# A change to a kernel

A Trainium2 kernel in raw Bass. Each change is traced through the code before it is run; then its result is given, and at the end why.

## The inputs

From the reference program:

~~~python
kernel_name = 'mk_audio_tower_d2_tok_audfeat256_r4_43ecfc'
~~~

The reference program's inputs, by name, type and shape:

~~~text
x: float32 [32, 750, 64]
L0_tok_score_proj: float32 [64, 1]
L0_attn_ln_gamma: float32 [64]
L0_attn_ln_beta: float32 [64]
L0_attn_Wq: float32 [64, 64]
L0_attn_bq: float32 [64]
L0_attn_Wk: float32 [64, 64]
L0_attn_bk: float32 [64]
L0_attn_Wv: float32 [64, 64]
L0_attn_bv: float32 [64]
L0_attn_Wpos: float32 [64, 64]
L0_attn_u_bias: float32 [4, 16]
L0_attn_v_bias: float32 [4, 16]
L0_attn_Wout: float32 [64, 64]
L0_attn_bout: float32 [64]
L0_ffn_gate_w: float32 [64, 8]
L0_ffn_gate_b: float32 [8]
L0_ffn_W1: float32 [8, 64, 128]
L0_ffn_b1: float32 [8, 128]
L0_ffn_W2: float32 [8, 128, 64]
L0_ffn_b2: float32 [8, 64]
L1_attn_x_r: float32 [8, 2048, 64]
L1_attn_y: float32 [8, 2048, 64]
L1_attn_W_in: float32 [64, 64]
L1_attn_b_in: float32 [64]
L1_attn_W_slice: float32 [8, 64]
L1_attn_b_slice: float32 [64]
L1_attn_temperature: float32 [1, 8, 1, 1]
L1_attn_W_q: float32 [8, 8]
L1_attn_b_q: float32 [8]
L1_attn_W_k: float32 [8, 8]
L1_attn_b_k: float32 [8]
L1_attn_W_v: float32 [8, 8]
L1_attn_b_v: float32 [8]
L1_attn_W_out: float32 [64, 64]
L1_attn_b_out: float32 [64]
L1_ffn_hl_w: float32 [4, 16, 64]
L1_ffn_hl_b: float32 [4, 16]
L1_ffn_wq: float32 [4, 4, 16, 16]
L1_ffn_wk: float32 [4, 16, 16]
L1_ffn_wv: float32 [4, 16, 16]
L1_ffn_gate_w: float32 [4, 4, 64]
L1_ffn_gate_b: float32 [4, 4]
L1_ffn_ln_g: float32 [16]
L1_ffn_ln_b: float32 [16]
L1_ffn_fc1_w: float32 [16, 16]
L1_ffn_fc1_b: float32 [16]
L1_ffn_fc2_w: float32 [16, 16]
L1_ffn_fc2_b: float32 [16]
L1_ffn_fnorm_g: float32 [16]
L1_ffn_fnorm_b: float32 [16]
L1_ffn_fgate_w: float32 [4, 64]
~~~

## The kernel

This version passes the check below. Parts that the changes do not touch are left out, as marked.

~~~python
from contextlib import ExitStack
import numpy as np
import concourse.bass as bass
from concourse import mybir
F32 = mybir.dt.float32
BF16 = mybir.dt.bfloat16
ALU = mybir.AluOpType
ACT = mybir.ActivationFunctionType
AX = mybir.AxisListType.X
NB = 32
N_IN = 750
S = N_IN // 2
D = 64
TP = 125
CI = N_IN // TP
NT = S // TP
H0, DH = 4, 16
NE, DE = 8, 128
HS, DS, G = 8, 8, 64
PS = HS // 2
# ... lines 21 to 28 left out
class Pack:
    def __init__(self):
        self.parts, self.at, self.width = [], {}, 0
    def add(self, name, array):
        array = np.asarray(array)
        rows, shape = array.shape[0], array.shape[1:]
        cols = int(np.prod(shape))
        self.at[name] = (rows, self.width, shape)
        self.parts.append(array.reshape(rows, cols))
        self.width += cols
    def build(self, dtype):
        out = np.zeros((128, self.width), dtype)
        at = 0
        for part in self.parts:
            out[:part.shape[0], at:at + part.shape[1]] = part
            at += part.shape[1]
        return out
    def view(self, tile, name):
        rows, at, shape = self.at[name]
# ... lines 48 to 53 left out
def shape_constants():
# ... lines 55 to 72 left out
    last = np.zeros((TP, NT, H0))
# ... lines 74 to 77 left out
    tie = np.zeros((TP, CI, N_IN))
    for t in range(CI):
# ... lines 80 to 87 left out
    pick = np.zeros((96, H0, TP))
    for h in range(H0):
# ... lines 90 to 95 left out
    b.add("earlier", np.tile(np.tril(np.ones((NE, NE)), -1).reshape(1, NE * NE), (TP, 1)))
# ... lines 97 to 110 left out
def weight_layout(w):
# ... lines 112 to 127 left out
    for h in range(H0):
        at = 64 if h % 2 == 0 else 0
# ... lines 130 to 133 left out
    va = z(96, H0, 32)
    va[:, :, :DH] = wv.reshape(96, H0, DH)
# ... lines 136 to 140 left out
    qT = z(DH, H0, 66)
    qT[:, :, :D] = g["Wq"].reshape(D, H0, DH).transpose(2, 1, 0)
    qT[:, :, D] = g["bq"].reshape(H0, DH).T
    qT[:, :, D + 1] = g["v_bias"].T
    posT = g["Wpos"].reshape(D, H0, DH).transpose(2, 1, 0)
# ... lines 146 to 154 left out
    k.add("b2", np.tile(m["b2"], (3, 1)))
# ... lines 156 to 205 left out
    k.add("wposT_swap", posT.reshape(DH, H0, D // 2, 2)[..., ::-1].reshape(DH, H0, D))
# ... lines 207 to 209 left out
        self.sem, self.base, self.n = sem, 0, 0
    def up(self, instruction):
        instruction.then_inc(self.sem, 1)
        self.n += 1
    def wait(self, eng):
        eng.wait_ge(self.sem, self.base + self.n)
    def link(self, eng, instruction):
        self.up(instruction)
        self.wait(eng)
def wait(eng, sem, value):
    if not isinstance(value, int) or value > 0:
        eng.wait_ge(sem, value)
def rounds(eng, step, lags, tally, n, period=2):
    peel = lags + period
    peel += (n - peel) % period
    for t in range(peel):
        if t == peel - period:
            before = tally.n
        step(t, t % period)
    per = tally.n - before
# ... lines 230 to 240 left out
def alive(b, n):
    return not isinstance(b, int) or 0 <= b < n
class Core:
    def __init__(self, nc, ctx, packs, nb):
        self.nc, self.nb = nc, nb
        fpack, bpack, wpack = packs
        self.sb = lambda name, shape, dt=F32: ctx.enter_context(nc.sbuf_tensor(name, shape, dt))
        self.sem = lambda name: nc.alloc_semaphore(name=name)
# ... lines 249 to 254 left out
        self.bank = ctx.enter_context(nc.psum_tensor("psum", [128, 8, 512], F32))
        self.h = self.sb("h_all", [TP, nb, NT * D])
        self.half = self.sb("minus_half", [TP, 4 * NT])
def score_tokens(k, x_dram, fpack_dram, bpack_dram, wpack_dram, s_dram, t):
    nc, nb = k.nc, k.nb
    tiles = nb * CI
    chunk = 4 * CI if nb % 4 == 0 else CI
# ... lines 262 to 269 left out
    with ExitStack() as ctx:
        xs = ctx.enter_context(nc.sbuf_tensor("x_chunks", [TP, 2, chunk, D], F32))
        prod = ctx.enter_context(nc.sbuf_tensor("prod", [TP, chunk, D], F32))
# ... lines 273 to 290 left out
        def _(dve):
# ... lines 292 to 306 left out
            w = W("score_w").rearrange("p (o f) -> p o f", o=1).to_broadcast((TP, chunk, D))
# ... lines 308 to 324 left out
            own.link(dve, nc.vector.tensor_scalar(t.gate[:], t.gate[:], 1.0, None, ALU.add))
            own.link(dve, nc.vector.reciprocal(t.gate[:], t.gate[:]))
            dve.wait_ge(const_loaded, 32)
            for par in range(2):
                for h in range(H0):
# ... lines 330 to 332 left out
            for n in range(2):
                own.up(nc.vector.tensor_copy(t.RW[0:D + 2, n, :], k.bank[0:D + 2, 2 + n, 0:H0 * D]))
        @block.scalar
        def _(act):
            act.wait_ge(scored, 1)
            nc.scalar.activation(t.gate[:], t.score[:], ACT.Exp, scale=-1.0).then_inc(gate_exp, 1)
        @block.tensor
        def _(pe):
            pe.wait_ge(w_loaded, 16)
            for n, name in enumerate(("wposT", "wposT_swap")):
                for h in range(H0):
# ... lines 344 to 351 left out
class SelectAttend:
    def __init__(self, k, ctx):
        nb = k.nb
        sb = lambda name, shape, dt=F32: ctx.enter_context(k.nc.sbuf_tensor(name, shape, dt))
        self.x = sb("x_tokens", [TP, 2, CI, D])
        self.score = sb("score", [TP, nb * CI])
        self.gate = sb("gate", [TP, nb * CI])
        self.s_row = sb("s_row", [TP, 2, N_IN])
        self.s_loc = sb("s_loc", [TP, CI])
# ... lines 361 to 367 stand in the diff
        self.rstd = sb("rstd", [TP, NT])
        self.xn = sb("xn", [TP, NT, 128])
        self.xT = sb("xT", [96, 2, S + 1])
        self.RW = sb("RW", [96, 2, H0 * D])
        self.rot = sb("rot", [128, 4, S])
        self.Q = sb("Q", [128, 2 * H0, 2, S])
        self.K = sb("K", [128, 2, H0, S])
        self.q_tok = sb("q_tok", [TP, NT, D])
        self.v_aug = sb("v_aug", [TP, 2, NT, 128])
        self.v_next = sb("v_next", [TP, 2, NT, D])
        self.qk = sb("qk_next", [TP, NT, D])
        self.s_next = sb("s_next", [TP, NT, H0])
        self.mx = sb("mx", [TP, NT, H0])
# ... lines 381 to 387 stand in the diff
        self.ctx = sb("ctx", [TP, NT, 128])
        self.ctxT = sb("ctxT", [96, S])
    def Qb(self, par):
        return self.Q[:, par * H0:(par + 1) * H0]
def select_attend(k, t, x_dram, s_dram):
    nc, nb, F, B, W, bank = k.nc, k.nb, k.F, k.B, k.W, k.bank
    sem = lambda n: k.sem("a_" + n)
    row_loaded, x_loaded, ranked, hot_ready, gathered, h_copied = map(sem, ("row_loaded", "x_loaded", "ranked", "hot", "gathered", "h_copied"))
    var_ready, rstd_ready, xn_ready, x_turned, xT_ready = map(sem, ("var", "rstd", "xn", "x_turned", "xT"))
    pv_ready, pa_ready = sem("proj_for_dve"), sem("proj_for_act")
    pv_free, pa_free = sem("proj_by_dve"), sem("proj_by_act")
# ... lines 399 to 404 stand in the diff
    def q_unit(it):
        return ((0, 0, 0, TP * (it + 1)), (1, TP * it, TP * (it + 1), TP * (NT - it)))
    def k_unit(jt):
        return ((0, TP * jt, 0, TP * (NT - jt)), (1, 0, TP * (NT - jt), TP * (jt + 1)))
    def rows(h):
# ... lines 410 to 415 stand in the diff
            def step(b, par):
                if alive(b, nb):
                    wait(sp, ranked, (b - 1) * CI)
                    wait(sp, x_loaded, b * 16)
                    wait(sp, row_loaded, b * 16)
                    sp.dma_start(t.s_row[:, par, :], s_row_of(b)).then_inc(row_loaded, 16)
                    sp.dma_start(t.x[:, par], x_dram[bass.ds(b, 1)].rearrange("o (c p) f -> p (o c) f", p=TP)
                                 ).then_inc(x_loaded, 16)
            def s_row_of(b):
                flat = s_dram.rearrange("(b c) p -> b (c p)", c=CI)
                return flat[bass.ds(b, 1), :].to_broadcast((TP, N_IN))
            rounds(sp, step, 3, Tally(own_sp), nb)
        @block.tensor
        def _(pe):
            def project(b, par, third):
# ... lines 431 to 444 left out
                if third < 2:
                    cols = slice(third * 128, (third + 1) * 128)
                    fill(0, [(full(1), t.RW[:, 0, cols], x)])
                    fill(1, [(full(2), W("wck")[:, third, :], x)])
                    fill(0, [(full(0), t.RW[:, 1, cols], x)])
# ... lines 450 to 455 left out
            def scores_for_exp(b, par, n):
                jt, h = units[n]
                if n == 0:
                    pe.wait_ge(maxT_ready, b + 1)
                wait(pe, e_done, b * NU + n - 1)
                out = bank[0:TP, 4 + n % 2, :]
                key = t.K[0:rows(h), par, h, jt * TP:(jt + 1) * TP]
                for part, q0, c0, cols in k_unit(jt):
                    nc.tensor.matmul(out[:, c0:c0 + cols], key, t.Qb(par)[0:rows(h), h, part, q0:q0 + cols],
                                     start=part == 0, stop=False, skip_group_check=True)
                    nc.tensor.matmul(out[:, c0:c0 + cols], B("pick_head")[:, h, :], t.maxT[:, par, q0:q0 + cols],
                                     start=False, stop=False, skip_group_check=True)
                nc.tensor.matmul(out[:, 0:TP], B("ident_b")[0:TP, 0:TP], B("m_low_k"),
                                 start=False, stop=False, skip_group_check=True)
                w = TP if jt == 0 else 2 * TP
                nc.tensor.matmul(out[:, 4 * TP - w:4 * TP], B("ident_b")[0:TP, 0:TP], B("m_up_k")[:, 2 * TP - w:],
                                 start=False, stop=True, skip_group_check=True).then_inc(e_ready, 1)
            def scores_for_max(b, par, n):
                it, h = units[n]
                if n == 0:
                    pe.wait_ge(Q_rows, (b + 1) * 2)
                    pe.wait_ge(pa_free, b * 5 + 5)
                wait(pe, m_free, b * NU + n - 1)
                out = bank[0:TP, 6 + n % 2, :]
                for part, j0, c0, cols in q_unit(it):
                    nc.tensor.matmul(out[:, c0:c0 + cols], t.Qb(par)[0:rows(h), h, part, it * TP:(it + 1) * TP],
                                     t.K[0:rows(h), par, h, j0:j0 + cols],
                                     start=part == 0, stop=False, skip_group_check=True)
                nc.tensor.matmul(out[:, it * TP:(it + 1) * TP], B("ident_b")[0:TP, 0:TP], B("m_low_q"),
                                 start=False, stop=False, skip_group_check=True)
                w = TP if it == NT - 1 else 2 * TP
                c0 = TP * (it + 1)
                nc.tensor.matmul(out[:, c0:c0 + w], B("ident_b")[0:TP, 0:TP], B("m_up_q")[:, 0:w],
# ... lines 489 to 502 stand in the diff
                for it in range(NT):
                    last = nc.tensor.transpose(bank[0:TP, 3, it * 128:(it + 1) * 128],
                                               t.cT[:, it * TP:(it + 1) * TP], F("ident"))
                last.then_inc(ctx_turned, 1)
# ... lines 507 to 518 left out
            def turn_max(b):
                pe.wait_ge(neg_ready, b + 1)
                pe.wait_ge(pa_free, min(5 * b + 9, 5 * nb) if isinstance(b, int) else b * 5 + 9)
                for it in range(NT):
                    last = nc.tensor.matmul(bank[0:96, 2, it * TP:(it + 1) * TP], t.neg_max[:, it, :],
                                            B("ident_b")[0:TP, 0:TP], start=True, stop=True)
# ... lines 525 to 537 stand in the diff
                for it in range(NT):
                    last = nc.tensor.transpose(bank[:, 0, it * TP:(it + 1) * TP], t.xn[:, it, :],
                                               F("ident")[0:TP, 0:TP])
                last.then_inc(x_turned, 1)
            def step(r, par):
# ... lines 543 to 550 left out
                for n in range(NU):
# ... lines 552 to 559 left out
                if alive(b2, nb):
                    weigh_values(b2, par, NU - 2)
                    weigh_values(b2, par, NU - 1)
# ... lines 563 to 566 left out
        def _(dve):
            own = Tally(own_dve)
            def projections(b, par, third):
                n = b * 6
                if third < 2:
                    wait(dve, Q_rows, b * 2 + third)
# ... lines 573 to 588 left out
                own.link(dve, nc.vector.tensor_reduce(flat3(t.s_next[:]), t.qk[:].rearrange("p a (h d) -> p (a h) d", h=H0),
                                                      AX, ALU.add))
                own.up(nc.vector.tensor_tensor(t.s_next[:], t.s_next[:], F("no_next"), ALU.add))
            def maxima(b, n):
# ... lines 593 to 595 left out
                dve.wait_ge(m_ready, b * NU + n + 1)
                nc.vector.tensor_reduce(t.mx[:, it, h:h + 1], bank[0:TP, 6 + n % 2, 0:4 * TP], AX,
                                        ALU.max).then_inc(m_free, 1)
            def negate_max(b):
                dve.wait_ge(m_free, (b + 1) * NU)
                own.link(dve, nc.vector.tensor_tensor(t.mx[:], t.mx[:], t.s_next[:], ALU.max))
                wait(dve, neg_turned, b)
                nc.vector.tensor_scalar(t.neg_max[:, :, 0:H0], t.mx[:], -1.0, None, ALU.mult).then_inc(neg_ready, 1)
                dve.wait_ge(neg_ready, b + 1)
                nc.vector.tensor_tensor(t.s_next[:], t.s_next[:], t.neg_max[:, :, 0:H0], ALU.add).then_inc(snext_ready, 1)
            def take(b, par):
# ... lines 607 to 615 stand in the diff
                wait(dve, ranked, b * CI + c)
                nc.vector.scalar_tensor_tensor(t.counted[:], t.s_row[:, par, :], t.s_loc[:, c:c + 1], B("tie")[:, c, :],
                                               ALU.subtract, ALU.is_ge,
                                               accum_out=t.rank[:, c:c + 1]).then_inc(ranked, 1)
            def one_hot(b):
                wait(dve, gathered, b)
                dve.wait_ge(ranked, (b + 1) * CI)
                for c in range(CI):
                    last = nc.vector.tensor_scalar(t.hot[:, c, :], F("iota"), t.rank[:, c:c + 1], None, ALU.is_equal)
                last.then_inc(hot_ready, 1)
            def divide(b, par):
                dve.wait_ge(enext_ready, b + 1)
                e = t.e_next[:, par, :]
                wide = lambda v: v.rearrange("p (a o) -> p a o", o=1).to_broadcast((TP, NT * H0, DH))
                own.up(nc.vector.tensor_tensor(t.e_v[:], t.v_next[:, par].rearrange("p a (h d) -> p (a h) d", h=H0),
# ... lines 631 to 639 left out
                for it in range(NT):
                    heads = slice(it * H0, (it + 1) * H0)
                    last = nc.vector.tensor_tensor(t.ctx[:, it, 0:D].rearrange("p (h d) -> p h d", h=H0), t.e_v[:, heads, :],
                                                   den[:, heads].rearrange("p (h o) -> p h o", o=1)
                                                   .to_broadcast((TP, H0, DH)), ALU.mult)
# ... lines 645 to 661 left out
            def normalise(b):
# ... lines 663 to 665 left out
                for it in range(NT):
                    last = nc.vector.tensor_scalar(t.xn[:, it, 0:D], t.h_new[:, it * D:(it + 1) * D],
                                                   t.mv[:, it, 0:1], t.rstd[:, it:it + 1], ALU.subtract, ALU.mult)
                last.then_inc(xn_ready, 1)
            def step(r, par):
# ... lines 671 to 680 left out
                for n in range(NU):
                    if alive(b1, nb):
                        maxima(b1, n)
                    if alive(r, nb):
                        if n < CI:
                            count(r, par, n)
                        if n == CI:
                            one_hot(r)
# ... lines 689 to 696 left out
        def _(act):
            def projections(b, par, third):
                n = b * 5
                if third == 0:
                    wait(act, e_ready, (b - 1) * NU)
                if third < 2:
                    for i in range(2):
                        act.wait_ge(pa_ready, n + 2 * third + i + 1)
                        for h in (2 * third, 2 * third + 1):
                            at = D if h % 2 == 0 else 0
                            src = bank[at:at + 32, 2, 0:S]
                            if i == 0:
                                last = nc.scalar.copy(t.K[at:at + 32, par, h, :], src)
                            else:
                                last = nc.scalar.copy(t.Qb(par)[at:at + 32, h, :, :],
                                                      src.rearrange("p (o q) -> p o q", o=1).to_broadcast((32, 2, S)))
# ... lines 713 to 727 stand in the diff
                act.wait_ge(ctxT_turned, b + 1)
                wait(act, out_ready, b)
                nc.scalar.copy(t.ctxT[0:D, :], bank[0:D, 3, 0:S]).then_inc(ctxT_ready, 1)
            def keep_max(b, par):
                act.wait_ge(neg_turned, b + 1)
                wait(act, e_ready, (b - 1) * NU)
                nc.scalar.copy(t.maxT[:, par, :], bank[0:96, 2, 0:S]).then_inc(maxT_ready, 1)
            def weigh_next(b, par):
                act.wait_ge(snext_ready, b + 1)
# ... lines 737 to 742 stand in the diff
                nc.scalar.activation(t.xT[0:D, par, 0:S], bank[0:D, 0, 0:S], ACT.Identity, bias=W("beta"),
                                     scale=W("gamma")).then_inc(xT_ready, 1)
            def step(r, par):
                b1, b2, b3 = r - 1, r - 2, r - 3
                if alive(b3, nb):
                    keep_context(b3)
                for third in range(3):
                    if alive(b1, nb):
                        projections(b1, 1 - par, third)
                    if third == 0 and alive(b2, nb):
                        weigh_next(b2, par)
                    if third == 1:
                        if alive(b3, nb):
# ... lines 756 to 764 stand in the diff
        @block.gpsimd
        def _(pool):
            own = Tally(own_pool)
            def rotations(b, par):
                wait(pool, e_ready, (b - 1) * NU)
                for p in range(2):
                    pool.wait_ge(pv_free, b * 6 + 2 * p + 2)
                    for h in (2 * p, 2 * p + 1):
                        at = 0 if h % 2 == 0 else D
                        for part, cols in ((0, S), (1, S - 1)):
                            a = t.rot[at:at + D, 2 * part, 0:cols]
# ... lines 776 to 781 stand in the diff
                own.link(pool, nc.gpsimd.tensor_tensor(t.rstd[:], t.rstd[:], F("eps_eps")[:, 0:NT], ALU.add))
                nc.gpsimd.tensor_tensor(t.rstd[:], t.rstd[:], k.half[:, 0:NT], ALU.pow).then_inc(rstd_ready, 1)
            def step(r, par):
# ... lines 785 to 790 stand in the diff
    def __init__(self, k, ctx, phase, bank=0, slots=2):
        nc = k.nc
        self.bank = k.bank[:, bank]
        sb = lambda name, shape, dt=F32: ctx.enter_context(nc.sbuf_tensor(phase + name, shape, dt))
        sem = lambda n: k.sem(phase + n)
# ... lines 796 to 811 left out
        for it in range(NT):
# ... lines 813 to 816 left out
        for it in range(NT):
# ... lines 818 to 825 left out
    def apply(self, dve, b):
# ... lines 827 to 830 left out
        for it in range(NT):
            last = nc.vector.tensor_scalar(self.xn[:, it, 0:D], self.h[:, it * D:(it + 1) * D], self.mv[:, it, 0:1],
                                           self.rstd[:, it:it + 1], ALU.subtract, ALU.mult)
# ... lines 834 to 837 left out
        for it in range(NT):
# ... lines 839 to 841 left out
    def keep(self, act, b, par, users):
# ... lines 843 to 846 left out
        nc.scalar.copy(self.xT[0:D, par, :], self.bank[0:D, 0:S]).then_inc(self.kept, 1)
def experts(k):
    nc, nb, F, B, W, bank = k.nc, k.nb, k.F, k.B, k.W, k.bank
    with ExitStack() as ctx:
        sb = lambda name, shape, dt=F32: ctx.enter_context(nc.sbuf_tensor("x_" + name, shape, dt))
        sem = lambda n: k.sem("x_" + n)
# ... lines 853 to 855 left out
        ahead, same = sb("ahead", [TP, NT, NE, NE], BF16), sb("same", [TP, NT, NE, NE], BF16)
# ... lines 857 to 865 left out
        own_x = [Tally(sem("own" + n)) for n in ("pe", "act", "pool")]
# ... lines 867 to 869 left out
        def _(pe):
            pe.wait_ge(cleared, 1)
            def up(b, par, e):
                n = b * NE + e
                if e == 0:
                    pe.wait_ge(cw_kept, b + 1)
                wait(pe, gelu_done, n - 1)
                nc.tensor.matmul(bank[:, 2 + e % 2, 0:S], W("w1")[:, e, :], norm.xT[:, par, :], start=True,
                                 stop=True).then_inc(hid_ready, 1)
                wait(pe, weighed, n - 1)
                nc.tensor.matmul(bank[:, 4 + e % 2, 0:S], B("pick_expert")[:, e, :], partsT[:, par, :], start=True,
                                 stop=True).then_inc(spread, 1)
            def go_down(b, e):
# ... lines 883 to 887 left out
                nc.tensor.matmul(bank[at:at + D, 6, 0:S], W("w2")[:, e, :], hidw[:, e % 2, :], start=e < 2,
                                 stop=e >= NE - 2, skip_group_check=True).then_inc(down, 1)
            def gate(b, par):
# ... lines 891 to 902 left out
            def finish(b, par):
                pe.wait_ge(y_kept, b + 1)
                wait(pe, added, b)
                for it in range(NT):
                    cols = slice(it * TP, (it + 1) * TP)
                    nc.tensor.matmul(bank[0:TP, 7, it * D:(it + 1) * D], yT[:, cols], F("two_halves"), start=True,
                                     stop=False, skip_group_check=True)
                    last = nc.tensor.matmul(bank[0:TP, 7, it * D:(it + 1) * D], partsTf[:, par, cols], W("b2"),
                                            start=False, stop=True, skip_group_check=True)
                last.then_inc(out_ready, 1)
            def step(r, par):
                b1, b2, b3 = r - 1, r - 2, r - 3
                for e in range(NE):
# ... lines 916 to 921 left out
                    if alive(r, nb):
# ... lines 923 to 925 left out
                        if e == 4:
                            gate(r, par)
                    if alive(b1, nb) and e == 7:
                        pe.wait_ge(norm.kept, min(r + 1, nb) if isinstance(r, int) else r + 1)
# ... lines 930 to 934 left out
        def _(act):
# ... lines 936 to 940 left out
            def keep_weights(b, par):
                act.wait_ge(cw_turned, b + 1)
                wait(act, spread, (b - 2) * NE)
                nc.scalar.copy(partsT[0:3 * NE, par, :], bank[0:3 * NE, 0, 0:S])
                wait(act, out_ready, b - 2)
                nc.scalar.copy(partsTf[:, par, :], bank[0:3 * NE, 0, 0:S]).then_inc(cw_kept, 1)
            def step(r, par):
# ... lines 948 to 955 left out
                if alive(b2, nb):
                    act.wait_ge(down, b2 * NE + NE)
                    wait(act, out_ready, b2)
                    nc.scalar.copy(yT[:], bank[:, 6, 0:S]).then_inc(y_kept, 1)
            rounds(act, step, 2, own_x[1], nb, 3)
        @block.vector
        def _(dve):
# ... lines 963 to 973 left out
            over_e = lambda a: a.rearrange("p (t o) -> p t o", o=1).to_broadcast((TP, NT, NE))
            def shift(b):
# ... lines 976 to 979 left out
                nc.vector.tensor_tensor(v3(shifted[:]), v3(lg), over_e(top[:]), ALU.subtract).then_inc(shift_ready, 1)
            CHOOSE = 3
            def choose(b, third):
                if third == 0:
# ... lines 984 to 987 left out
                    other = prob[:].rearrange("p (t o e) -> p t o e", t=NT, o=1).to_broadcast((TP, NT, NE, NE))
                    mine = prob[:].rearrange("p (t e o) -> p t e o", t=NT, o=1).to_broadcast((TP, NT, NE, NE))
                    own.up(nc.vector.tensor_tensor(same[:], other, mine, ALU.is_equal))
                    own.up(nc.vector.tensor_tensor(ahead[:], other, mine, ALU.is_gt))
                if third == 1:
                    own.wait(dve)
                    early = B("earlier").rearrange("p (o e) -> p o e", o=1).to_broadcast((TP, NT, NE * NE))
# ... lines 995 to 998 left out
                if third == 2:
# ... lines 1000 to 1004 left out
                    own.link(dve, nc.vector.tensor_tensor(rest[:], cw[:], parts[:, :, 0:NE], ALU.subtract))
                    own.link(dve, nc.vector.tensor_copy(parts[:, :, NE:2 * NE], rest[:]))
                    nc.vector.tensor_tensor(parts[:, :, 2 * NE:], rest[:], parts[:, :, NE:2 * NE],
                                            ALU.subtract).then_inc(cw_ready, 1)
# ... lines 1009 to 1037 left out
def slices(k):
    nc, nb, F, W, bank = k.nc, k.nb, k.F, k.W, k.bank
    R = HS * DS1
    with ExitStack() as ctx:
        sb = lambda name, shape, dt=F32: ctx.enter_context(nc.sbuf_tensor("s_" + name, shape, dt))
        sem = lambda n: k.sem("s_" + n)
# ... lines 1044 to 1046 left out
        E, ET = sb("E", [TP, NT, HS * G]), sb("ET", [128, 2, PS, S])
# ... lines 1048 to 1062 left out
        own_x = [Tally(sem("own" + n)) for n in ("pe", "act", "pool")]
# ... lines 1064 to 1066 left out
        def _(pe):
# ... lines 1068 to 1084 left out
            def turn_weights(b, p):
                pe.wait_ge(e_done, b + 1)
                wait(pe, eT_done, b * PS + p - 1)
                for it in range(NT):
                    last = nc.tensor.transpose(bank[:, 6 + p % 2, it * TP:(it + 1) * TP], E[:, it, p * 128:(p + 1) * 128],
                                               F("ident")[0:TP, 0:TP])
                last.then_inc(g_ready, 1)
            def gather_slices(b):
                pe.wait_ge(tin_ready, b + 1)
                flat = tin[:].rearrange("p (t h) d -> p t (h d)", t=NT)
                for p in range(PS):
                    for it in range(NT):
                        last = nc.tensor.matmul(bank[:, 1, p * 2 * DS1:(p + 1) * 2 * DS1],
                                                E[:, it, p * 128:(p + 1) * 128],
# ... lines 1099 to 1126 left out
            def spread(b, par):
                pe.wait_ge(OB_ready, b + 1)
                for p in range(PS):
                    last = nc.tensor.matmul(bank[32 * p:32 * p + 32, 0, 0:S], OB[:, p, :], ET[:, par, p, :], start=True,
                                            stop=True, skip_group_check=True)
# ... lines 1132 to 1138 left out
            def project_out(b):
                pe.wait_ge(att_ready, b + 1)
                for it in range(NT):
                    out = bank[0:TP, 0, it * D:(it + 1) * D]
                    nc.tensor.matmul(out, attT[:, it * TP:(it + 1) * TP], W("w_out_s"), start=True, stop=False,
                                     skip_group_check=True)
                    last = nc.tensor.matmul(out, norm.xT[D:D + 1, 0, it * TP:(it + 1) * TP], W("b_out_s")[D:D + 1, :],
                                            start=False, stop=True, skip_group_check=True)
                last.then_inc(res_ready, 1)
            def step(r, par):
                b1, b2, b3 = r - 1, r - 2, r - 3
                one_, two, three = alive(b1, nb), alive(b2, nb), alive(b3, nb)
                if three:
                    pe.wait_ge(norm.kept, min(r, nb) if isinstance(r, int) else r)
                    pe.wait_ge(rT_kept, min(r - 1, nb) if isinstance(r, int) else r - 1)
# ... lines 1154 to 1182 left out
        def _(act):
            def exps(b):
                act.wait_ge(sh_ready, (b + 1) * NT)
                wait(act, sl_ready, b)
                nc.scalar.activation(E[:], shifted[:], ACT.Exp).then_inc(e_done, 1)
            def keep_weights(b, par, p):
                act.wait_ge(g_ready, b * PS + p + 1)
                wait(act, out_ready, b - 1)
                nc.scalar.copy(ET[:, par, p, :], bank[:, 6 + p % 2, 0:S]).then_inc(eT_done, 1)
            def keep_projected(b):
                act.wait_ge(kqv_ready, b + 1)
                wait(act, o_ready, b)
                nc.scalar.copy(kq[:], bank[0:R, 5, 0:128])
                nc.scalar.copy(vals[:], bank[:, 5, 128:128 + PS * DS]).then_inc(kq_kept, 1)
            def attention_exps(b):
                act.wait_ge(shA_ready, b + 1)
                wait(act, OB_ready, b)
                for hh in range(2):
                    rows = slice(hh * G, (hh + 1) * G)
                    last = nc.scalar.activation(EA[rows, :, rows], shA[rows], ACT.Exp)
                last.then_inc(eA_done, 1)
            def step(r, par):
# ... lines 1205 to 1214 left out
                if two:
                    act.wait_ge(eA_turned, b2 + 1)
                    wait(act, o_ready, b2)
                    nc.scalar.copy(EAT[:], bank[:, 5, :]).then_inc(eAT_kept, 1)
                if one_:
# ... lines 1220 to 1223 left out
                    nc.scalar.copy(rT[:, 1 - par, :], bank[:, 0, 0:S]).then_inc(rT_kept, 1)
# ... lines 1225 to 1228 left out
        def _(dve):
# ... lines 1230 to 1243 left out
            own.up(nc.vector.tensor_tensor(WL[0:D + 1].rearrange("p (h g) -> p h g", h=HS),
                                           bank[0:D + 1, 6, :].rearrange("p (h g) -> p h g", h=HS),
                                           rtemp[0:D + 1].rearrange("p (h o) -> p h o", o=1)
                                           .to_broadcast((D + 1, HS, G)), ALU.mult))
            nc.vector.tensor_tensor(MB[:], bank[0:R, 7, 0:R], F("slice_block"), ALU.mult).then_inc(folded_kept, 1)
            nc.vector.memset(norm.carry[:], 0.0).then_inc(set_up, 1)
            def less_max(b, it):
# ... lines 1251 to 1255 left out
                nc.vector.tensor_tensor(by_head(shifted[:, it, :]), by_head(bank[0:TP, 2 + it, :]),
                                        own_top.rearrange("p (h o) -> p h o", o=1).to_broadcast((TP, HS, G)),
                                        ALU.subtract).then_inc(sh_ready, 1)
            def divide(b):
                dve.wait_ge(e_done, b + 1)
                own.link(dve, nc.vector.tensor_reduce(sumv[:], E[:].rearrange("p t (h g) -> p (t h) g", h=HS), AX, ALU.add))
# ... lines 1262 to 1266 left out
                nc.vector.tensor_tensor(tin[:, :, 0:DS], bank[0:TP, 1, 0:NT * D].rearrange("p (a d) -> p a d", d=DS),
                                        r.to_broadcast((TP, NT * HS, DS)), ALU.mult)
                nc.vector.tensor_copy(tin[:, :, DS:DS1], r).then_inc(tin_ready, 1)
                wait(dve, r_turned, b)
                for it in range(NT):
                    last = nc.vector.tensor_copy(
                        rwide[:, it, :].rearrange("p (q c) -> p q c", q=PS)[:, :, 0:2 * DS].rearrange("p q (h d) -> p q h d", h=2),
                        rsum[:, it * HS:(it + 1) * HS].rearrange("p (q h o) -> p q h o", q=PS, o=1)
                        .to_broadcast((TP, PS, 2, DS)))
                last.then_inc(rwide_ready, 1)
            def slice_tokens(b):
# ... lines 1278 to 1285 left out
                for hh in range(2):
                    rows, cols = slice(hh * G, (hh + 1) * G), slice(hh * DS1, hh * DS1 + DS)
                    last = nc.vector.tensor_tensor(owned[rows, :, cols], sl[rows, :, cols],
                                                   rnorm[rows, :].rearrange("p (a o) -> p a o", o=1)
                                                   .to_broadcast((G, PS, DS)), ALU.mult)
                last.then_inc(tok_ready, 1)
            def turned_tokens(b):
# ... lines 1293 to 1300 left out
                nc.vector.tensor_tensor(keys[:], F("own_pair"), bothT[:].rearrange("p (o g) -> p o g", o=1)
                                        .to_broadcast((R, PS, G)), ALU.mult).then_inc(keys_ready, 1)
            def shift(b):
# ... lines 1304 to 1307 left out
                nc.vector.tensor_tensor(shA[:], sc, topA[:].rearrange("p (a o) -> p a o", o=1)
                                        .to_broadcast((128, PS, G)), ALU.subtract).then_inc(shA_ready, 1)
            def attended(b):
# ... lines 1311 to 1316 left out
                for hh in range(2):
                    rows = slice(hh * G, (hh + 1) * G)
                    last = nc.vector.tensor_tensor(OB[rows, :, hh * DS:(hh + 1) * DS], o[rows],
                                                   sumA[rows, :].rearrange("p (a o) -> p a o", o=1)
                                                   .to_broadcast((G, PS, DS)), ALU.mult)
# ... lines 1322 to 1365 left out
    nc, W, bank = k.nc, k.W, k.bank
# ... lines 1367 to 1398 left out
def query_experts(k, res, qk_dram, out):
    nc, nb, F, B, W, bank = k.nc, k.nb, k.F, k.B, k.W, k.bank
    units = [(0, (h,), 3 * TP) for h in range(HE)] + [(1, (0, 1), 2 * TP), (1, (2, 3), 2 * TP), (2, (0, 1, 2, 3), TP)]
    UE = len(units)
    LAG = 4
    NU = EE * UE
# ... lines 1405 to 1407 left out
    with ExitStack() as ctx:
        sb = lambda name, shape, dt=F32: ctx.enter_context(nc.sbuf_tensor("qe_" + name, shape, dt))
        sem = lambda n: k.sem("q_" + n)
# ... lines 1411 to 1416 left out
        v_aug, nz = sb("v_aug", [TP, 3, NT, 128]), sb("nz", [128, 3, S])
        top, neg, maxT = sb("top", [TP, NT, QE]), sb("neg", [TP, NT, QE], BF16), sb("maxT", [QE, S], BF16)
        E, cT = sb("E", [TP, 4, 512]), sb("cT", [128, EE, S])
# ... lines 1420 to 1445 left out
        own_x = [Tally(sem("own" + n)) for n in ("pe", "act", "sp")]
        block = ctx.enter_context(nc.Block())
        steps = {i * (NU + LAG) // 30: i for i in range(30)}
# ... lines 1449 to 1451 left out
        def _(sp):
            rows_of = qk_dram.rearrange("(a d) p i s -> p d a i s", d=DH2)
            keys_of = qk_dram.rearrange("(h a d) p i s -> a p i d h s", a=2, d=DH2)
            def stack(b, par):
                wait(sp, e_ready, (b - 2) * NU)
# ... lines 1457 to 1465 left out
            def step(r, par):
# ... lines 1467 to 1469 left out
                if alive(b, nb):
                    sp.wait_ge(h_ready, (b + 1) * 16)
                    wait(sp, stored, b * 16)
                    sp.dma_start(out[bass.ds(b, 1)].rearrange("o (c p) f -> p (o c) f", p=TP),
# ... lines 1474 to 1477 left out
        def _(pe):
# ... lines 1479 to 1499 left out
            def mask(out, heads, cols, at, name):
                out = out[:, 0:len(heads) * cols].rearrange("p (i c) -> p i c", c=cols)[:, :, at:at + TP]
                rhs = B(name).rearrange("p (o c) -> p o c", o=1).to_broadcast((TP, len(heads), TP))
                return nc.tensor.matmul(out, B("ident_b")[0:TP, 0:TP], rhs, start=False, stop=True, skip_group_check=True)
            def scores_for_max(b, par, n):
                e, u = divmod(n, UE)
                back, heads, cols = units[u]
                it = NT - 1 - back
                out = bank[0:TP, 6 + n % 2, :]
                wait(pe, m_read, b * NU + n - 1)
                for i, h in enumerate(heads):
                    nc.tensor.matmul(out[:, i * cols:(i + 1) * cols], Q[0:RS, par, h * EE + e, it * TP:(it + 1) * TP],
                                     K[0:RS, par, h, 0:cols], start=i == 0, stop=False, skip_group_check=True)
                mask(out, heads, cols, cols - TP, "m_low_q").then_inc(m_ready, 1)
            def scores_for_exp(b, par, n):
                e, u = divmod(n, UE)
                jt, heads, cols = units[u]
# ... lines 1517 to 1519 left out
                wait(pe, e_done, b * NU + n - 1)
# ... lines 1521 to 1523 left out
                mask(out, heads, cols, 0, "m_low_k").then_inc(e_ready, 1)
            def weigh_values(b, par, n):
                e, u = divmod(n, UE)
                jt, heads, cols = units[u]
                pe.wait_ge(e_done, b * NU + n + 1)
# ... lines 1529 to 1535 left out
            def turn_max(b):
                pe.wait_ge(neg_ready, b + 1)
                pe.wait_ge(nz_done, min(b + 2, nb) if isinstance(b, int) else b + 2)
# ... lines 1539 to 1606 left out
        def _(act):
            def first_part(b, i):
                act.wait_ge(p_ready, b * (NP + 1) + i + 1)
                if i == 0:
                    wait(act, parts_stored, b * 16)
                nc.scalar.copy(parts[:, 0, i, :], bank[:, 1, 0:S]).then_inc(hi_done, 1)
            def keep_values(b, par):
                act.wait_ge(p_ready, (b + 1) * (NP + 1))
                wait(act, v_done, (b - 2) * NU)
                nc.scalar.copy(flat3(v_aug[:, par]), bank[0:TP, 1, 0:NT * 128]).then_inc(v_kept, 1)
            def exponentials(b, n):
                _, heads, cols = units[n % UE]
                act.wait_ge(e_ready, b * NU + n + 1)
                wait(act, v_done, b * NU + n - 3)
                used = slice(0, len(heads) * cols)
                nc.scalar.activation(E[:, n % 4, used], bank[0:TP, 4 + n % 2, used], ACT.Exp).then_inc(e_done, 1)
            def tail(b, n):
# ... lines 1624 to 1629 left out
                if n == 4:
                    act.wait_ge(g_ready, b + 1)
                    nc.scalar.activation(flat3(gex[:]), flat3(gl[:]), ACT.Exp).then_inc(gex_done, 1)
# ... lines 1633 to 1635 left out
                if n == 14:
                    act.wait_ge(fx_turned, b + 1)
                    wait(act, h1T_ready, b)
                    nc.scalar.copy(fxT[0:D, :], bank[0:D, 3, 0:S]).then_inc(fxT_kept, 1)
# ... lines 1640 to 1642 left out
                if n == 25:
                    act.wait_ge(fo_turned, b + 1)
                    wait(act, fl_ready, b)
                    nc.scalar.copy(foT[:], bank[0:D, 3, 0:S]).then_inc(foT_kept, 1)
                if n == 27:
                    act.wait_ge(fs_ready, b + 1)
                    nc.scalar.activation(fl[:], fl[:], ACT.Exp).then_inc(fex_done, 1)
            def step(r, par):
                b1, b2, b3 = r - 1, r - 2, r - 3
                for n in range(NU + LAG):
                    if alive(b2, nb):
                        if n == 1:
                            act.wait_ge(neg_turned, b2 + 1)
                            wait(act, max_stacked, b2 * 16)
                            nc.scalar.copy(maxT[:], bank[0:QE, 1, 0:S]).then_inc(maxT_kept, 1)
# ... lines 1658 to 1674 left out
        def _(dve):
# ... lines 1676 to 1697 left out
            def maxima(b, n):
                e, u = divmod(n, UE)
                back, heads, cols = units[u]
# ... lines 1701 to 1703 left out
                dve.wait_ge(m_ready, b * NU + n + 1)
# ... lines 1705 to 1707 left out
            def negate_max(b):
                dve.wait_ge(m_read, (b + 1) * NU)
# ... lines 1710 to 1726 left out
            def tail(b, par, n):
# ... lines 1728 to 1735 left out
                if n == 4:
# ... lines 1737 to 1741 left out
                    nc.vector.tensor_tensor(heads, heads, gtop[:].rearrange("p (a o) -> p a o", o=1)
                                            .to_broadcast((TP, NT * HE, EE)), ALU.subtract).then_inc(g_ready, 1)
# ... lines 1744 to 1787 left out
                if n == 27:
# ... lines 1789 to 1791 left out
                    nc.vector.tensor_tensor(fl[:].rearrange("p (t h) -> p t h", t=NT), lg,
                                            fs[:].rearrange("p (t o) -> p t o", o=1).to_broadcast((TP, NT, HE)),
                                            ALU.subtract).then_inc(fs_ready, 1)
# ... lines 1795 to 1811 left out
            def leave_rest(b, i):
                dve.wait_ge(hi_done, b * NP + i + 1)
                wait(dve, parts_done, (b - 1) * NP + i + 1)
                nc.vector.tensor_tensor(rest[:, i, :], bank[:, 1, 0:S], parts[:, 0, i, :],
                                        ALU.subtract).then_inc(rest_ready, 1)
# ... lines 1817 to 1841 left out
            def keep_context(b, par, e):
                dve.wait_ge(v_done, b * NU + UE * (e + 1))
# ... lines 1844 to 1847 left out
        def _(pool):
            own = Tally(own_pool)
            def other_parts(b, i):
                pool.wait_ge(rest_ready, b * NP + i + 1)
                own.link(pool, nc.gpsimd.tensor_tensor(parts[:, 1, i, :], rest[:, i, :], zeros[:], ALU.add))
                nc.gpsimd.tensor_tensor(parts[:, 2, i, :], rest[:, i, :], parts[:, 1, i, :],
                                        ALU.subtract).then_inc(parts_done, 1)
# ... lines 1855 to 1903 left out
    nb = x.shape[0]
# ... lines 1905 to 1910 left out
~~~

## The check

Each version is built for the chip and then run in the instruction-level simulator with its race detector on. The run must end, and the outputs must be finite and agree with the reference within bounds. A version can fail by a data race, a semaphore race, a deadlock, NaN or inf, wrong values, a read of memory that it has not written, or a refusal by the build. The simulator fills memory that was never written with NaN and refuses most reads of bytes that still belong to an earlier tile.

## Change 1, to the kernel above

~~~diff
--- before.py
+++ after.py
@@ -361,7 +361,9 @@
         self.xg = sb("x_gated", [TP, CI, D])
         self.counted = sb("counted", [TP, N_IN], BF16)
         self.rank = sb("rank", [TP, CI])
-        self.hot = sb("one_hot", [TP, CI, S])
+        self.hot = sb("one_hot", [TP, CI, S], BF16)
+        self.x3 = sb("x_three", [TP, CI, 3, D], BF16)
+        self.x_rest = sb("x_left", [TP, CI, D])
         self.h_new = sb("h_new", [TP, NT * D])
         self.stats = sb("stats", [TP, NT, 6])
         self.mv = sb("mean_var", [TP, NT, 2])
@@ -381,7 +383,7 @@
         self.neg_max = sb("neg_max", [TP, NT, 96], BF16)
         self.maxT = sb("maxT", [96, 2, S], BF16)
         self.e_next = sb("e_next", [TP, 2, NT * H0])
-        self.E = sb("E", [TP, 4, 4 * TP])
+        self.E = sb("E", [TP, 8, 4 * TP])
         self.cT = sb("cT", [128, S])
         self.e_v = sb("e_v", [TP, NT * H0, DH])
         self.den = sb("den", [TP, NT, H0])
@@ -399,6 +401,7 @@
     Q_rows = sem("Q_rows")
     m_ready, m_free, e_ready, e_done, pv_done = map(sem, ("m_ready", "m_free", "e_ready", "e_done", "pv_done"))
     neg_ready, neg_turned, maxT_ready, snext_ready, enext_ready = map(sem, ("neg", "neg_turned", "maxT", "snext", "enext"))
+    xg_ready, x_first, x_split = sem("x_gated"), sem("x_first"), sem("x_split")
     cT_ready, ctx_turned, ctx_ready, ctxT_turned, ctxT_ready, out_ready, out_added = map(
         sem, ("cT", "c_turned", "ctx", "ctx_turned", "ctxT", "out", "out_added"))
     own_dve, own_act, own_pool, own_pe, own_sp = map(sem, ("own_dve", "own_act", "own_pool", "own_pe", "own_sp"))
@@ -410,6 +413,9 @@
         return 96 if h % 2 == 0 else 128
     units = [(tile, h) for tile in range(NT) for h in range(H0)]
     NU = len(units)
+    def slot_free(b, n):
+        before = n - 8 if n >= 8 else (n + 8 if n < NU - 8 else n) - NU
+        return b * NT + before // H0 + 1
     with nc.Block() as block:
         @block.sync
         def _(sp):
@@ -489,14 +495,18 @@
                                  start=False, stop=True, skip_group_check=True).then_inc(m_ready, 1)
             def weigh_values(b, par, n):
                 jt, h = units[n]
+                if h < H0 - 1:
+                    return
                 pe.wait_ge(e_done, b * NU + n + 1)
-                if n == 0:
+                if jt == 0:
                     wait(pe, out_added, b)
                 for part, q0, c0, cols in k_unit(jt):
-                    last = nc.tensor.matmul(bank[32 * h:32 * h + 32, 3, q0:q0 + cols],
-                                            t.v_aug[:, par, jt, 32 * h:32 * h + 32], t.E[:, n % 4, c0:c0 + cols],
-                                            start=(jt == 0 and part == 0), stop=(jt == NT - 1 and part == 1),
-                                            skip_group_check=True)
+                    for g in range(H0):
+                        last = nc.tensor.matmul(bank[32 * g:32 * g + 32, 3, q0:q0 + cols],
+                                                t.v_aug[:, par, jt, 32 * g:32 * g + 32],
+                                                t.E[:, (jt * H0 + g) % 8, c0:c0 + cols],
+                                                start=(jt == 0 and part == 0), stop=(jt == NT - 1 and part == 1),
+                                                skip_group_check=True)
                 last.then_inc(pv_done, 1)
             def turn_context(b):
                 pe.wait_ge(cT_ready, b + 1)
@@ -525,13 +535,15 @@
                 last.then_inc(neg_turned, 1)
             def gather(b):
                 pe.wait_ge(hot_ready, b + 1)
+                pe.wait_ge(x_split, b + 1)
                 wait(pe, xT_ready, b)
                 wait(pe, pv_free, b * 6)
                 for it in range(NT):
                     for c in range(CI):
-                        last = nc.tensor.matmul(bank[0:TP, 0, it * D:(it + 1) * D],
-                                                t.hot[:, c, it * TP:(it + 1) * TP], t.xg[:, c, :],
-                                                start=c == 0, stop=c == CI - 1)
+                        for i in range(3):
+                            last = nc.tensor.matmul(bank[0:TP, 0, it * D:(it + 1) * D],
+                                                    t.hot[:, c, it * TP:(it + 1) * TP], t.x3[:, c, i, :],
+                                                    start=c == 0 and i == 0, stop=c == CI - 1 and i == 2)
                 last.then_inc(gathered, 1)
             def turn_tokens(b):
                 pe.wait_ge(xn_ready, b + 1)
@@ -607,9 +619,9 @@
                 own.up(nc.vector.tensor_scalar(t.s_loc[:], t.score[:, bass.ds(b * CI, CI)], 1.0, None, ALU.mult))
                 wait(dve, gathered, b)
                 dve.wait_ge(x_loaded, (b + 1) * 16)
-                own.up(nc.vector.tensor_tensor(t.xg[:], t.x[:, par],
-                                               t.gate[:, bass.ds(b * CI, CI)].rearrange("p (c o) -> p c o", o=1)
-                                               .to_broadcast((TP, CI, D)), ALU.mult))
+                nc.vector.tensor_tensor(t.xg[:], t.x[:, par],
+                                        t.gate[:, bass.ds(b * CI, CI)].rearrange("p (c o) -> p c o", o=1)
+                                        .to_broadcast((TP, CI, D)), ALU.mult).then_inc(xg_ready, 1)
                 own.wait(dve)
                 dve.wait_ge(row_loaded, (b + 1) * 16)
             def count(b, par, c):
@@ -713,15 +725,15 @@
                         last.then_inc(pa_free, 1)
                     return
                 act.wait_ge(pa_ready, n + 5)
-                wait(act, pv_done, (b - 1) * NU)
+                wait(act, pv_done, (b - 1) * NT)
                 nc.scalar.copy(flat3(t.v_aug[:, par]), bank[0:TP, 2, 0:NT * 128]).then_inc(pa_free, 1)
             def exponentials(b, n):
                 act.wait_ge(e_ready, b * NU + n + 1)
-                wait(act, pv_done, b * NU + n - 3)
-                nc.scalar.activation(t.E[:, n % 4], bank[0:TP, 4 + n % 2, 0:4 * TP], ACT.Exp,
+                wait(act, pv_done, slot_free(b, n))
+                nc.scalar.activation(t.E[:, n % 8], bank[0:TP, 4 + n % 2, 0:4 * TP], ACT.Exp,
                                      scale=float(D) ** -0.5).then_inc(e_done, 1)
             def keep_context(b):
-                act.wait_ge(pv_done, (b + 1) * NU)
+                act.wait_ge(pv_done, (b + 1) * NT)
                 wait(act, ctx_turned, b)
                 nc.scalar.copy(t.cT[:], bank[:, 3, 0:S]).then_inc(cT_ready, 1)
             def keep_divided(b):
@@ -737,6 +749,9 @@
                 wait(act, out_added, b - 1)
                 nc.scalar.activation(t.e_next[:, par, :], flat3(t.s_next[:]), ACT.Exp,
                                      scale=float(D) ** -0.5).then_inc(enext_ready, 1)
+            def first_part(b):
+                act.wait_ge(xg_ready, b + 1)
+                nc.scalar.copy(t.x3[:, :, 0, :], t.xg[:]).then_inc(x_first, 1)
             def receive(b, par):
                 act.wait_ge(x_turned, b + 1)
                 wait(act, pv_ready, (b - 1) * 6)
@@ -756,9 +771,11 @@
                             keep_divided(b3)
                         if alive(b2, nb):
                             keep_max(b2, par)
-                if alive(b2, nb):
-                    for n in range(NU):
+                for n in range(NU):
+                    if alive(b2, nb):
                         exponentials(b2, n)
+                    if alive(r, nb) and n == 1:
+                        first_part(r)
                 if alive(r, nb):
                     receive(r, par)
             rounds(act, step, 3, Tally(own_act), nb)
@@ -776,6 +793,13 @@
                             c = t.rot[at:at + D, 2 * part + 1, 0:cols]
                             last = nc.gpsimd.tensor_tensor(t.Qb(par)[at:at + D, h, part, 0:cols], a, c, ALU.add)
                     last.then_inc(Q_rows, 1)
+            def other_parts(b):
+                wait(pool, Q_rows, min(2 * b, 2 * nb) if isinstance(b, int) else 2 * b)
+                pool.wait_ge(x_first, b + 1)
+                own.up(nc.gpsimd.tensor_tensor(t.x_rest[:], t.xg[:], t.x3[:, :, 0, :], ALU.subtract))
+                own.link(pool, nc.gpsimd.tensor_tensor(t.x3[:, :, 1, :], t.xg[:], t.x3[:, :, 0, :], ALU.subtract))
+                nc.gpsimd.tensor_tensor(t.x3[:, :, 2, :], t.x_rest[:], t.x3[:, :, 1, :],
+                                        ALU.subtract).then_inc(x_split, 1)
             def normalise(b):
                 pool.wait_ge(var_ready, b + 1)
                 own.link(pool, nc.gpsimd.tensor_tensor(t.rstd[:], t.mv[:, :, 1], F("one_eps")[:, 0:NT], ALU.mult))
@@ -785,6 +809,7 @@
                 if alive(r - 1, nb):
                     rotations(r - 1, 1 - par)
                 if alive(r, nb):
+                    other_parts(r)
                     normalise(r)
             rounds(pool, step, 3, own, nb)
 class Norm:
~~~

### Trace

1. The hunks, in order.
- Tiles: `hot` becomes BF16; new `x3` [125,6,3,64] BF16 and `x_rest` [125,6,64] F32.
- `E` grows from 4 to 8 slots of 500 F32.
- New semaphores `xg_ready`, `x_first`, `x_split`.
- New `slot_free(b, n)`, a threshold on `pv_done`.
- `weigh_values` runs only at h = 3, four heads at once into bank 3; `pv_done` rises NT = 3 times a batch, not NU = 12.
- `gather` waits on `x_split` and runs three bf16 matmuls per chunk into bank 0.
- `take`: the `xg` write increments `xg_ready` and no longer `own`.
- ScalarE thresholds on `pv_done` are rescaled; `E[:, n % 8]`.
- New `first_part` on ScalarE, placed after `exponentials` at n = 1.
- New `other_parts` on GpSimd, before `normalise(r)`.

2. Space. Growth per partition: `E` 4×500×4 = 8000 B, `x3` 6×3×64×2 = 2304 B, `x_rest` 1536 B; `hot` shrinks from 9000 B to 4500 B. Net 7340 B. Printed large tiles: `h_all` 32×192×4 = 24576, `Q` 8×2×375×4 = 24000, `K` 12000, `E` 16000, `s_row` 6000, `rot` 6000. The three pack widths are left out, so the total cannot be formed. With `x_chunks` and `prod`, which are live beside these tiles in `score_tokens`, the printed part is near 144 KB against the roughly 208 KiB that the Trainium skill, "SBUF — State Buffer", gives as usable.

3. Is an `E` slot overwritten before its reader ends? Writer slot is n % 8, reader slot `(jt * H0 + g) % 8`, the same for unit n = 4·jt + g. Units 0–3 and 8–11 share slots 0–3; units 4–7 use slots 4–7.
- n = 0..3: before = n + 8 − 12 = −4..−1, `// 4` = −1, threshold 3b. That is jt = 2 of batch b−1, the last reader of slots 0–3.
- n = 4..7: before = −8..−5, `// 4` = −2, threshold 3b − 1, jt = 1 of batch b−1, the reader of slots 4–7.
- n = 8..11: before = 0..3, threshold 3b + 1, jt = 0 of batch b.
For b = 0: 0, −1, 1; `wait` skips values not above zero. For b = 31: 93, 92, 94. Each threshold names the right reader.

4. Read side of `E`. `pe.wait_ge(e_done, b * NU + n + 1)` at n = 3, 7, 11 asks for all four exponentials of the tile, each with its own increment from ScalarE alone. `pv_done` rides on the last matmul; the Trainium skill, "TensorE: Matmul & The Clock Gate", states that matmuls start and end in program order, so one increment covers eight.

5. Does `slot_free(b, 8)` = 3b + 1 close a cycle? The tail `weigh_values(b2, par, NU - 2)`, `NU - 1` shows a lag of two, so unit 3 is weighed near n = 5. It needs `e_done` 12b + 4 and, for b > 0, `out_added` b, and `scores_for_exp(8)` comes later. The loop body, lines 552–559, is left out. The tail call with n = 10 returns; n = 11 increments. Other waits: `(b - 1) * NT` is the end of batch b−2, the last reader of `v_aug[:, par]`; `(b + 1) * NT` is the end of batch b. Both keep their old meaning. No further `pv_done` wait is printed; VectorE lines 631–639 are left out.

6. Bank 3 accumulation. Head g writes partitions 32g..32g+31, one quadrant each. `start` at jt = 0, part 0 clears bits only on the written quadrant, as the Trainium skill, "PSUM — Partial Sum Buffer", states, so the four starts leave one another intact. Per quadrant the order stays part 0, part 1, next jt. The four are column tiles over the same rows 0–124, not row tiles. `if jt == 0: wait(pe, out_added, b)` precedes the first write at n = 3, as `n == 0` did.

7. Writers of `x3`. Plane 0: `first_part` after `xg_ready` b + 1. GpSimd waits for `x_first` b + 1, which also implies the finished `xg` write. `x_rest` = xg − hi in F32; plane 1 = the same difference rounded to bf16; `own.link` waits for `own.n`, which counts both the `up` and the `link`, so plane 2 reads finished data. `x_split` follows, and `gather` waits for it. All three planes are written in full before the first read.

8. Reuse across batches. `take(b)` holds `wait(dve, gathered, b)` before writing `xg`. `gather(b−1)` waited on `x_split` b, after all GpSimd reads of `xg` and, through `x_first`, ScalarE's. `first_part(b)` overwrites plane 0 after `xg_ready` b + 1, hence after `gathered` b; `other_parts(b)` sits behind `x_first`. The chain covers `xg`, `x3` and `x_rest`.

9. The removed `own.up`. `own.wait(dve)` still covers the `s_loc` write. `x[:, par]` is reloaded after `wait(sp, ranked, (b - 1) * CI)`; is the `xg` instruction of batch b−2 finished by then? It was formerly covered by `own.wait`. Now `count` follows it on VectorE with no semaphore on that instruction. This is a read followed by a foreign write. The `ranked` increments come from six later VectorE instructions, each firing at completion, on a queue the skill calls strict FIFO. The printed `divide` and `rotations` already signal on a last instruction for earlier writes. The skill's warning concerns a same-engine read-after-write, and no VectorE instruction reads `xg`. A small residual risk stays.

10. Cycles from the new waits. ScalarE blocks at n = 1 for `xg_ready` r + 1; `take(r)` needs `gathered` r, from round r−1, and the DMA. Its place in the VectorE step (lines 671–680) is left out, but `count` at n = 0 needs `s_loc`, so it precedes the loop. At that point ScalarE has finished its projections, `keep_max` and exponentials 0 and 1. GpSimd: `wait(pool, Q_rows, 2 * b)` is met by its own `rotations(r − 1)` just before. `gather(r)` needs `hot_ready` (VectorE, n = 6), so it lies late in the round; `x_split` needs only exponential 1 and `xg_ready`, both early. With r = 0, 1, `b2` is dead and `first_part` still runs; `alive(r, nb)` stops it at r = 32. `rounds` measures `per` from the tally, so the changed counts follow.

11. Legality and values. `gather` has two bf16 operands and an fp32 PSUM output; 0 and 1 are exact in `hot`. `is_equal` works on F32 `iota` and `rank`. GpSimd touches SBUF only, with mixed F32 and BF16 inputs; the same mix stands in `other_parts` of `query_experts`, where `rest` is subtracted against `parts`, whose dtype line is left out. The groups in bank 0 run one after another: 18 matmuls, `start` on the first; a later start clears bits, not finished data. Three bf16 parts carry about 24 mantissa bits, so the sum restores `xg` to fp32 rounding.

12. Weighing. The ring thresholds, the rescaled counts and the split chain agree with the printed code. The riskiest new access is the overwrite of `E` slots 0–3 at n = 8, closed by `wait(act, pv_done, slot_free(b, n))` = 3b + 1. Possible only: the `x` reload of step 9, then an unseen ordering cycle or space. The forecast is a pass.

Verdict before the run: it passes the check (chance of passing: 77 in 100).

### Result

The version passed the check. It also gave the right result on a Trainium2 chip.

## Why change 1 passed

A near version failed with a data race:

~~~text
RaceCondition: Serialization hazard (Pool instruction with Q7 core 0 reading SBUF partitions 64-79 then Pool instruction with Q7 core 4 reading SBUF partitions 64-79): the earlier instruction is Pool instruction #19 and engine Pool is only synchronized with Pool instructions through #15 when the current instruction issues; two Q7 cores both reading, or both writing, the same 16 SBUF partitions at the same time can corrupt data and hang the Pool engine (seen on trn2 hardware). Make the Pool engine wait for the earlier instruction's completion before it issues the current one.
Earlier instruction:
[cut]
~~~

From that version to this one:

~~~diff
--- before.py
+++ after.py
@@ -795,4 +795,5 @@
                     last.then_inc(Q_rows, 1)
             def other_parts(b):
+                wait(pool, Q_rows, min(2 * b, 2 * nb) if isinstance(b, int) else 2 * b)
                 pool.wait_ge(x_first, b + 1)
                 own.up(nc.gpsimd.tensor_tensor(t.x_rest[:], t.xg[:], t.x3[:, :, 0, :], ALU.subtract))
~~~

The weakest place was on GpSimd, where `other_parts(r)` now comes directly after `rotations(r - 1, 1 - par)`. The last add of `rotations` is head 3, `at = D`: it reads `t.rot` partitions 64–127 and writes `Qb` there. The first subtraction of `other_parts` reads `t.xg` and `t.x3` on partitions 0–124, so both read partitions 64–79. `pool.wait_ge(x_first, b + 1)` counts ScalarE only. `wait(pool, Q_rows, min(2 * b, 2 * nb) ...)` keeps it right: `rotations(b - 1)` raises `Q_rows` twice, to 2b, the second time on that last add, so the subtraction starts after it completes.

Without that line the near version failed: core 0 and core 4 both reading partitions 64–79, Pool synchronized through #15 with #19 open. The pair is likely that add and the `x_rest` subtraction; the message is cut. The rule comes from the message: two Q7 cores must not read the same 16 partitions at once, with no shared tensor needed. The Trainium skill, "GPSIMD Engine Reference", states that consecutive Pool instructions are no barrier between cores. Previously `normalise` followed `rotations` behind `var_ready`; that this ordered them likely runs through left-out lines. The near version on a chip: not run.

The trace in hindsight. The trace reached the pass without the real risk. Step 12 named the `E` overwrite as riskiest; step 10 met `wait(pool, Q_rows, 2 * b)` only as a cycle check and never asked what it orders. Step 11 looked at GpSimd operands for legality alone. Steps 3 and 7 carried the forecast; their thresholds recount correctly (93, 92, 94 at b = 31). Step 9 is wrong that the `xg` instruction has no semaphore: the diff puts `.then_inc(xg_ready, 1)` on it, and only a wait for it ahead of `count` is missing. Step 10 is wrong that `x_split` needs "only" exponential 1 and `xg_ready`: it also waits for `rotations(r - 1)` through `Q_rows`. Steps 2, 5, 10 and 11 rested on left-out lines, step 5 on a guessed loop lag, step 9 on queue order. The run settles space, cycles and the `x` reload for this check; the chip run gave the right result.

To carry over. A wait on another engine's semaphore does not supply it unless that engine, before it signals, has waited for the earlier instruction, directly or through a chain of waits on other engines.
